# Moving the output projection, residual and layer-norm stage half a batch later, and splitting the softmax normalisation into per-pair pieces

A Trainium2 kernel in raw Bass, reviewed for correctness before it was run.

## The reference

~~~python
import numpy as np
import jax
import jax.numpy as jnp
def _softmax(x, axis=-1):
    return jax.nn.softmax(x, axis=axis)
def _gelu(x):
    return jax.nn.gelu(x, approximate=True)
def _silu(x):
    return jax.nn.silu(x)
def _sigmoid(x):
    return jax.nn.sigmoid(x)
def _layernorm(x, axis=-1, eps=1e-05):
    m = jnp.mean(x, axis=axis, keepdims=True)
    v = jnp.var(x, axis=axis, keepdims=True)
    return (x - m) / jnp.sqrt(v + eps)
def _scatter_add(tgt, idx, src, axis=0):
    return tgt.at[idx].add(src)
def _segment_sum(src, seg, n):
    return jax.ops.segment_sum(src, seg, n)
kernel_name = 'mk_xattn_seq_d2_seqx_r4_6c12bf'
def setup_inputs(seed: int=0):
    np.random.seed(seed)
    _w = jnp.asarray
    def _rec_inputs():
        import jax
        import jax.numpy as jnp
        _rk = jax.random.key(seed)
        x = -0.000125 + 0.9999 * jax.random.normal(jax.random.fold_in(_rk, 1), (16, 128, 1024), jnp.float32)
        _lenS = 128 - jax.random.randint(jax.random.fold_in(_rk, 7), (16,), 0, max(1, 128 // 4) + 1, jnp.int32)
        _lenS2 = 128 - jax.random.randint(jax.random.fold_in(_rk, 8), (16,), 0, max(1, 128 // 4) + 1, jnp.int32)
        _ctx_4096P = jax.random.normal(jax.random.fold_in(_rk, 11), (16, 16, 1024), jnp.float32)
        _ctx_4096c = jax.random.dirichlet(jax.random.fold_in(_rk, 511), 0.3 * jnp.ones((16,), jnp.float32), (16, 128))
        _ctx_4096t = jnp.einsum('bsk,bkd->bsd', _ctx_4096c, _ctx_4096P)
        _ctx_4096t = _ctx_4096t * jax.lax.rsqrt(jnp.mean(jnp.square(_ctx_4096t)) + 1e-12) * 0.953939
        ctx_4096 = -1.52775e-05 + 0.999936 * (_ctx_4096t + 0.3 * jax.random.normal(jax.random.fold_in(_rk, 611), (16, 128, 1024), jnp.float32))
        _validS = jnp.arange(128)[None, :] < _lenS[:, None]
        _validS2 = jnp.arange(128)[None, :] < _lenS2[:, None]
        _causal = jnp.tril(jnp.ones((128, 128), dtype=bool))
        mask_Bx1x4096_ff1 = jnp.where(jnp.ones((16, 1, 1024), dtype=bool), 1.0, 0.0).astype(jnp.float32)
        return (x, ctx_4096, mask_Bx1x4096_ff1)
    x, ctx_4096, mask_Bx1x4096_ff1 = _rec_inputs()
    def _L0_xattn_setup():
        import jax, jax.numpy as jnp
        import numpy as np
        B, C, N, H = (16, 128, 1024, 8)
        key = jax.random.key(seed)
        ks = jax.random.split(key, 10)
        s = 0.02
        return {'rgb_emb': jax.random.normal(ks[0], (B, C, N), jnp.float32), 'geo_emb': jax.random.normal(ks[1], (B, C, N), jnp.float32), 'wq_rgb': jax.random.normal(ks[2], (C, C), jnp.float32) * s, 'wk_rgb': jax.random.normal(ks[3], (C, C), jnp.float32) * s, 'wv_rgb': jax.random.normal(ks[4], (C, C), jnp.float32) * s, 'wq_point': jax.random.normal(ks[5], (C, C), jnp.float32) * s, 'wk_point': jax.random.normal(ks[6], (C, C), jnp.float32) * s, 'wv_point': jax.random.normal(ks[7], (C, C), jnp.float32) * s, 'proj_r2p': jax.random.normal(ks[8], (C, C), jnp.float32) * s, 'proj_p2r': jax.random.normal(ks[9], (C, C), jnp.float32) * s}
    _L0_xattn_all = _L0_xattn_setup()
    _L0_xattn_in = {k: v for k, v in _L0_xattn_all.items() if k in ('wq_rgb', 'wk_rgb', 'wv_rgb', 'wq_point', 'wk_point', 'wv_point', 'proj_r2p', 'proj_p2r')}
    del _L0_xattn_all
    def _L1_xattn_setup():
        import jax, jax.numpy as jnp
        import numpy as np
        NUM_HEADS = 8
        CHUNK = 64
        EPS = 1e-05
        NEG = -1000000000.0
        def _chunk_attn(q, k, v, masks, W_in, b_in, W_out, b_out):
            N, C, T = q.shape
            H, Dh = (NUM_HEADS, C // NUM_HEADS)
            nc = T // CHUNK
            Wq, Wk, Wv = jnp.split(W_in, 3, axis=0)
            bq, bk, bv = jnp.split(b_in, 3, axis=0)
            def proj(t, W, b):
                t = t.transpose(0, 2, 1) @ W.T + b
                return t.reshape(N, nc, CHUNK, H, Dh)
            qh = proj(q, Wq, bq)
            kh = proj(k, Wk, bk)
            vh = proj(v, Wv, bv)
            scale = 1.0 / jnp.sqrt(jnp.asarray(Dh, q.dtype))
            scores = jnp.einsum('bnqhd,bnkhd->bnhqk', qh, kh) * scale
            km = masks[:, 0, :].reshape(N, nc, CHUNK)
            scores = scores + jnp.where(km[:, :, None, None, :] > 0, 0.0, NEG)
            attn = jax.nn.softmax(scores, axis=-1)
            out = jnp.einsum('bnhqk,bnkhd->bnqhd', attn, vh).reshape(N, T, C)
            out = out @ W_out.T + b_out
            out = out.transpose(0, 2, 1) * masks
            return out
        key = jax.random.key(seed)
        ks = jax.random.split(key, 8)
        N, C, T = (4, 128, 1024)
        x = jax.random.normal(ks[0], (N, C, T), dtype=jnp.float32)
        q = jax.random.normal(ks[1], (N, C, T), dtype=jnp.float32)
        k = jax.random.normal(ks[2], (N, C, T), dtype=jnp.float32)
        v = jax.random.normal(ks[3], (N, C, T), dtype=jnp.float32)
        masks = jnp.ones((N, 1, T), dtype=jnp.float32)
        s = 1.0 / np.sqrt(C)
        W_in = jax.random.normal(ks[4], (3 * C, C), dtype=jnp.float32) * s
        b_in = jnp.zeros((3 * C,), dtype=jnp.float32)
        W_out = jax.random.normal(ks[5], (C, C), dtype=jnp.float32) * s
        b_out = jnp.zeros((C,), dtype=jnp.float32)
        return {'x': x, 'q': q, 'k': k, 'v': v, 'masks': masks, 'W_in': W_in, 'b_in': b_in, 'W_out': W_out, 'b_out': b_out}
    _L1_xattn_all = _L1_xattn_setup()
    _L1_xattn_in = {k: v for k, v in _L1_xattn_all.items() if k in ('W_in', 'b_in', 'W_out', 'b_out')}
    del _L1_xattn_all
    return {'x': x, 'ctx_4096': ctx_4096, 'mask_Bx1x4096_ff1': mask_Bx1x4096_ff1, 'L0_xattn_wq_rgb': _L0_xattn_in['wq_rgb'], 'L0_xattn_wk_rgb': _L0_xattn_in['wk_rgb'], 'L0_xattn_wv_rgb': _L0_xattn_in['wv_rgb'], 'L0_xattn_wq_point': _L0_xattn_in['wq_point'], 'L0_xattn_wk_point': _L0_xattn_in['wk_point'], 'L0_xattn_wv_point': _L0_xattn_in['wv_point'], 'L0_xattn_proj_r2p': _L0_xattn_in['proj_r2p'], 'L0_xattn_proj_p2r': _L0_xattn_in['proj_p2r'], 'L1_xattn_W_in': _L1_xattn_in['W_in'], 'L1_xattn_b_in': _L1_xattn_in['b_in'], 'L1_xattn_W_out': _L1_xattn_in['W_out'], 'L1_xattn_b_out': _L1_xattn_in['b_out']}
def reference(x, ctx_4096, mask_Bx1x4096_ff1, L0_xattn_wq_rgb, L0_xattn_wk_rgb, L0_xattn_wv_rgb, L0_xattn_wq_point, L0_xattn_wk_point, L0_xattn_wv_point, L0_xattn_proj_r2p, L0_xattn_proj_p2r, L1_xattn_W_in, L1_xattn_b_in, L1_xattn_W_out, L1_xattn_b_out):
    import jax
    import jax.numpy as jnp
    def _L0_xattn_ref(rgb_emb, geo_emb, wq_rgb, wk_rgb, wv_rgb, wq_point, wk_point, wv_point, proj_r2p, proj_p2r):
        import jax, jax.numpy as jnp
        import numpy as np
        B, C, N, H = (16, 128, 1024, 8)
        rgb = jnp.transpose(rgb_emb, (0, 2, 1))
        geo = jnp.transpose(geo_emb, (0, 2, 1))
        b, n, c = rgb.shape
        d = c // H
        scale = d ** (-0.5)
        def heads(x, w):
            return (x @ w.T).reshape(b, n, H, d).transpose(0, 2, 1, 3)
        def xca(q, k, v):
            attn = jax.nn.softmax(jnp.einsum('bhni,bhnj->bhij', q, k) * scale, axis=-1)
            out = jnp.einsum('bhnd,bhde->bhne', v, attn)
            return out.transpose(0, 2, 1, 3).reshape(b, n, c)
        res_p2r = xca(heads(rgb, wq_rgb), heads(geo, wk_point), heads(geo, wv_point)) @ proj_p2r.T
        res_r2p = xca(heads(geo, wq_point), heads(rgb, wk_rgb), heads(rgb, wv_rgb)) @ proj_r2p.T
        rgb_att = jnp.transpose(rgb + res_p2r, (0, 2, 1))
        geo_att = jnp.transpose(geo + res_r2p, (0, 2, 1))
        return rgb_att + geo_att
    def _L1_xattn_ref(x, q, k, v, masks, W_in, b_in, W_out, b_out):
        import jax, jax.numpy as jnp
        import numpy as np
        NUM_HEADS = 8
        CHUNK = 64
        EPS = 1e-05
        NEG = -1000000000.0
        def _chunk_attn(q, k, v, masks, W_in, b_in, W_out, b_out):
            N, C, T = q.shape
            H, Dh = (NUM_HEADS, C // NUM_HEADS)
            nc = T // CHUNK
            Wq, Wk, Wv = jnp.split(W_in, 3, axis=0)
            bq, bk, bv = jnp.split(b_in, 3, axis=0)
            def proj(t, W, b):
                t = t.transpose(0, 2, 1) @ W.T + b
                return t.reshape(N, nc, CHUNK, H, Dh)
            qh = proj(q, Wq, bq)
            kh = proj(k, Wk, bk)
            vh = proj(v, Wv, bv)
            scale = 1.0 / jnp.sqrt(jnp.asarray(Dh, q.dtype))
            scores = jnp.einsum('bnqhd,bnkhd->bnhqk', qh, kh) * scale
            km = masks[:, 0, :].reshape(N, nc, CHUNK)
            scores = scores + jnp.where(km[:, :, None, None, :] > 0, 0.0, NEG)
            attn = jax.nn.softmax(scores, axis=-1)
            out = jnp.einsum('bnhqk,bnkhd->bnqhd', attn, vh).reshape(N, T, C)
            out = out @ W_out.T + b_out
            out = out.transpose(0, 2, 1) * masks
            return out
        out = _chunk_attn(q, k, v, masks, W_in, b_in, W_out, b_out) + x
        mu = jnp.mean(out, axis=2, keepdims=True)
        var = jnp.mean(jnp.square(out - mu), axis=2, keepdims=True)
        return (out - mu) * jax.lax.rsqrt(var + EPS)
    x = _L0_xattn_ref(x, ctx_4096, L0_xattn_wq_rgb, L0_xattn_wk_rgb, L0_xattn_wv_rgb, L0_xattn_wq_point, L0_xattn_wk_point, L0_xattn_wv_point, L0_xattn_proj_r2p, L0_xattn_proj_p2r)
    x = _L1_xattn_ref(x, ctx_4096, ctx_4096, ctx_4096, mask_Bx1x4096_ff1, L1_xattn_W_in, L1_xattn_b_in, L1_xattn_W_out, L1_xattn_b_out)
    return x
_drawn_inputs = setup_inputs
def setup_inputs(seed=0):
    import zlib
    import numpy as np
    out = dict(_drawn_inputs(seed))
    spreads = {'L1_xattn_b_in': (0.0, 0.572), 'L1_xattn_b_out': (0.0, 0.8)}
    factors = {'L0_xattn_wq_rgb': 8.0,
     'L0_xattn_wk_rgb': 8.0,
     'L0_xattn_wv_rgb': 5.906,
     'L0_xattn_wq_point': 8.0,
     'L0_xattn_wk_point': 8.0,
     'L0_xattn_wv_point': 6.357,
     'L0_xattn_proj_r2p': 5.729,
     'L0_xattn_proj_p2r': 6.144}
    for name, (base, spread) in spreads.items():
        noise = np.random.default_rng([zlib.crc32(name.encode()), seed]).standard_normal(out[name].shape)
        drawn = base * np.exp(spread * noise) if base else spread * noise
        out[name] = jnp.asarray(drawn.astype(out[name].dtype))
    for name, factor in factors.items():
        out[name] = (out[name] * factor).astype(out[name].dtype)
    return out
~~~

## The kernel before

This version passed the check below.

~~~python
from contextlib import ExitStack
import concourse.bass as bass
from concourse import mybir
B, C, T, H = 16, 128, 1024, 8
D = C // H
CH = 64
PR = 2 * CH
NP = T // PR
HALF = T // 2
SCALE = float(D) ** -0.5
NEG = -1.0e9
PTS = 2
OFF = -1.0e30
EPS = 1e-5
F32 = mybir.dt.float32
BF16 = mybir.dt.bfloat16
ALU = mybir.AluOpType
ACT = mybir.ActivationFunctionType
AX_X = mybir.AxisListType.X
TAIL = ["wo0", "wo1"]
FRONT = ["k0", "k1", "q0", "q1", "M", "V0", "A", "V1", "S", "QA", "PM", "y0", "y1"]
PLACE = {0: ["k0", "k1"], 1: ["q0", "q1"], 2: ["M", "V0"], 3: ["A", "V1"], 4: ["S"], 5: ["QA"],
         6: ["PM"], 7: ["y0", "y1"]}
USES = len(TAIL) + len(FRONT)
def program(nc, x, g, xT, gT, mask, mask_ck, w_l0, w_v, w_qkv, wo, b_col, b_v, consts,
            indicator, out):
    with ExitStack() as ctx:
        def sb(name, shape, dt=F32):
            return ctx.enter_context(nc.sbuf_tensor(name, shape, dt))
        def ps(name):
            return ctx.enter_context(nc.psum_tensor(name, [C, HALF], F32))
        def sem(name):
            return ctx.enter_context(nc.semaphore(name))
        X = sb("X", [C, 2, T])
        G = sb("G", [C, 2, T])
        XT = sb("XT", [C, T])
        GT = sb("GT", [C, T])
        mrow = sb("mrow", [2, NP, CH])
        WL0 = sb("WL0", [C, 6, C])
        WV = sb("WV", [C, 2, C])
        WQKV = sb("WQKV", [C, 3, C])
        WOZ = sb("WOZ", [C, 4, C])
        bcol = sb("bcol", [C, 4])
        bv = sb("bv", [C, C])
        ident = sb("ident", [C, C])
        onesbd = sb("onesbd", [C, 2, D])
        offb = sb("offb", [C, C])
        i2b = sb("i2b", [C, CH], BF16)
        indb = sb("indb", [2, C], BF16)
        nb = sb("nb", [C, B * NP])
        halfneg = sb("halfneg", [C, 1])
        epsc = sb("epsc", [C, 1])
        carrier = sb("carrier", [C, 1])
        Msb = sb("Msb", [C, C])
        Asb = sb("Asb", [C, 2, C])
        Ssb = sb("Ssb", [C, 2, C])
        nmx0 = sb("nmx0", [C, 2])
        E0 = sb("E0", [C, 2, C])
        sum0 = sb("sum0", [C, 2])
        rs0 = sb("rs0", [C, 2])
        ET = sb("ET", [C, 2, C])
        QAsb = sb("QAsb", [C, 2, C])
        WY = sb("WY", [C, 2, C])
        Y = sb("Y", [C, 2, T])
        qs = sb("qs", [C, T])
        qb = sb("qb", [C, 2, T], BF16)
        ks = sb("ks", [C, 2, T])
        kb = sb("kb", [C, T], BF16)
        Qz0, Qz1 = sb("Qz0", [C, H, T]), sb("Qz1", [C, H, T])
        Kz0, Kz1 = sb("Kz0", [C, H, T], BF16), sb("Kz1", [C, H, T], BF16)
        Qz, Kz = [Qz0, Qz1], [Kz0, Kz1]
        Vz = sb("Vz", [C, 2, NP, H, 2, D])
        mbias = sb("mbias", [2, 2, NP, CH], BF16)
        nmx = sb("nmx", [C, 2, H], BF16)
        mex = sb("mex", [C, 2, H, CH], BF16)
        bones = sb("bones", [C, 2, CH], BF16)
        PT = sb("PT", [C, PTS, HALF])
        den = sb("den", [C, HALF])
        On = sb("On", [C, 2, NP, 2, CH])
        R = sb("R", [C, T])
        maskb = sb("maskb", [C, T])
        stats = sb("stats", [C, 2, 6])
        mv = sb("mv", [C, 2])
        ve = sb("ve", [C, 1])
        rstd = sb("rstd", [C, 1])
        misc = [ps("misc0"), ps("misc1")]
        MX = [ps("mx0"), ps("mx1")]
        SC = [ps("sc0"), ps("sc1")]
        PVb, DN = ps("pv"), ps("dn")
        consts_in = sem("consts_in")
        setup = sem("setup")
        setup_pool = sem("setup_pool")
        setup_act = sem("setup_act")
        zeroed_pool, zeroed_dve = sem("zeroed_pool"), sem("zeroed_dve")
        maskb_in = sem("maskb_in")
        turned_in = sem("turned_in")
        loaded = [sem("loaded0"), sem("loaded1")]
        misc_ready = [sem("misc_ready0"), sem("misc_ready1")]
        misc_out = [sem("misc_out0"), sem("misc_out1")]
        l0_max, l0_exp, l0_turned = sem("l0_max"), sem("l0_exp"), sem("l0_turned")
        cast_k, cast_q = sem("cast_k"), sem("cast_q")
        q_spread = [sem("q_spread0"), sem("q_spread1")]
        k_spread = [sem("k_spread0"), sem("k_spread1")]
        mbias_ready = sem("mbias_ready")
        mx_ready, mx_taken, m_ready = sem("mx_ready"), sem("mx_taken"), sem("m_ready")
        sc_ready, exp_done = sem("sc_ready"), sem("exp_done")
        pv_done = sem("pv_done")
        den_out, raw_out = sem("den_out"), sem("raw_out")
        rden_done, norm_done = sem("rden_done"), sem("norm_done")
        added = sem("added")
        stats_done, aggr_done, ve_done, rstd_done = sem("stats_done"), sem("aggr_done"), sem("ve_done"), sem("rstd_done")
        normed = sem("normed")
        stored = sem("stored")
        NCONST = 11 + 16
        class At:
            def __init__(self, i, par):
                self.i, self.par = i, par
            def b(self, shift=0):
                return self.i * 2 + (self.par + shift)
            def first(self, shift=0):
                return isinstance(self.i, int) and self.b(shift) < 0
        def past(eng, s, at, per, shift, extra):
            if isinstance(at.i, int) and per * at.b(shift) + extra <= 0:
                return
            eng.wait_ge(s, at.i * (2 * per) + (per * (at.par + shift) + extra))
        def use(at, name):
            if at is None:
                n = FRONT.index(name)
                return n % 2, n // 2, 0
            n = USES * (at.par + 1) - 4 + (TAIL + FRONT).index(name)
            if at is LAST:
                n -= len(FRONT)
            return n % 2, n // 2, at.i * USES
        def wait_use(eng, sems, at, name, back):
            bank, turn, base = use(at, name)
            if isinstance(base, int) and base + turn + back <= 0:
                return
            eng.wait_ge(sems[bank], base + (turn + back))
        def take(eng, at, name):
            wait_use(eng, misc_ready, at, name, 1)
            return misc[use(at, name)[0]]
        def put(eng, at, name):
            wait_use(eng, misc_out, at, name, 0)
            return misc[use(at, name)[0]]
        def evicted(eng, at, name):
            wait_use(eng, misc_out, at, name, 1)
        def out_sem(at, name):
            return misc_out[use(at, name)[0]]
        def ready_sem(at, name):
            return misc_ready[use(at, name)[0]]
        START = At(-1, 1)
        def fr(at):
            return None if at is START else at
        def nxt(at):
            return (at.par + 1) % 2
        def batches(eng, body):
            body(START)
            body(At(0, 0))
            body(At(0, 1))
            with eng.Fori(1, B // 2 - 1) as i:
                body(At(i, 0))
                body(At(i, 1))
            body(At(B // 2 - 1, 0))
            body(At(B // 2 - 1, 1))
            body(None)
        def has_front(at):
            return at is START or not (isinstance(at.i, int) and at.b() == B - 1)
        def following(at):
            return At(at.i, 1) if at.par == 0 else At(at.i + 1, 0)
        LAST = At(B // 2, 0)
        def wait_spread(eng, sems, at, shift=0):
            par = (at.par + shift) % 2
            turn = (at.par + shift - par) // 2
            eng.wait_ge(sems[par], at.i * (16 * H) + 16 * H * (turn + 1))
        def wait_loaded(eng, at, shift):
            par = (at.par + shift) % 2
            turn = (at.par + shift - par) // 2
            eng.wait_ge(loaded[par], at.i * 32 + 32 * (turn + 1))
        block = ctx.enter_context(nc.Block())
        @block.sync
        def _(sp):
            def load(par, b):
                for dst, src in ((G, g), (X, x)):
                    sp.dma_start(dst[:, par, :], src[b]).then_inc(loaded[par], 16)
            def load_turned(b):
                for dst, src in ((XT, xT), (GT, gT)):
                    sp.dma_start(dst[:], src[b].rearrange("(p t) c -> p (t c)", t=T // C)).then_inc(turned_in, 16)
                sp.dma_start(mrow[:], mask[b].rearrange("o (p c k) -> (o c) p k", c=2, k=CH)).then_inc(turned_in, 16)
            def load_mask(b):
                sp.dma_start(maskb[:], mask[b].to_broadcast([C, T])).then_inc(maskb_in, 16)
            sp.dma_start(WL0[:], w_l0.rearrange("p (a c) -> p a c", c=C)).then_inc(consts_in, 16)
            load_turned(0)
            load(0, 0)
            for dst, src in ((WV, w_v.rearrange("p (a c) -> p a c", c=C)), (WQKV, w_qkv.rearrange("p (a c) -> p a c", c=C)),
                             (bcol[:, 0:3], b_col), (ident, consts[:, 0:C]),
                             (onesbd, consts[:, C:C + 2 * D].rearrange("p (c d) -> p c d", c=2)),
                             (Asb[:, 0, 0:CH], consts[:, 160:160 + CH]), (offb, consts[:, 224:224 + C]),
                             (nb, mask_ck), (Msb[0:2, :], indicator)):
                sp.dma_start(dst if dst.__class__ is bass.AP else dst[:], src).then_inc(consts_in, 16)
            sp.dma_start(bv[:], b_v.to_broadcast([C, C])).then_inc(consts_in, 16)
            sp.wait_ge(setup_pool, 1)
            for c in range(2):
                for hh in range(2):
                    for gg in range(4):
                        sp.dma_start(WOZ[32 * gg + D * c:32 * gg + D * c + D, 2 * c + hh, :],
                                     wo[D * (4 * hh + gg):D * (4 * hh + gg) + D, :]).then_inc(consts_in, 16)
            load_mask(0)
            load(1, 1)
            def body(at):
                if at is None:
                    at = LAST
                par, n = at.par, nxt(at)
                more = not (at is LAST or isinstance(at.i, int) and at.b(2) >= B)
                if at is not START and more:
                    wait_use(sp, misc_ready, at, "k0", 1)
                    load(par, at.b(2))
                if at is START:
                    sp.wait_ge(zeroed_pool, 2)
                elif at.first(-1):
                    sp.wait_ge(zeroed_dve, 2)
                if at is not LAST and has_front(at):
                    past(sp, cast_k, at, 2, 1, 2)
                    for h in range(H):
                        sp.dma_start(Kz[n][D * h:D * h + D, h, :], kb[D * h:D * h + D, :]).then_inc(k_spread[n], 16)
                    evicted(sp, fr(at), "q1")
                    for h in range(H):
                        sp.dma_start(Qz[n][D * h:D * h + D, h, :], qs[D * h:D * h + D, :]).then_inc(q_spread[n], 16)
                if at is not START and not at.first(-1):
                    past(sp, normed, at, 1, -1, 1)
                    sp.dma_start(out[at.b(-1)], R[:]).then_inc(stored, 16)
                    if at is not LAST:
                        load_mask(at.b())
                if more:
                    evicted(sp, fr(at), "S")
                    load_turned(at.b(2))
            batches(sp, body)
            sp.wait_ge(stored, 16 * B)
        @block.gpsimd
        def _(pool):
            pool.memset(WOZ[:], 0.0).then_inc(setup_pool, 1)
            pool.memset(Vz[:], 0.0).then_inc(setup_pool, 1)
            pool.memset(halfneg[:], -0.5).then_inc(setup_pool, 1)
            pool.memset(epsc[:], EPS).then_inc(setup_pool, 1)
            pool.memset(Kz0[:], 0.0).then_inc(zeroed_pool, 1)
            pool.memset(Qz0[:], 0.0).then_inc(zeroed_pool, 1)
            pool.wait_ge(setup_pool, 4)
            pool.wait_ge(setup, 4)
            def spread_max(at, p):
                n = NP * at.par + p
                past(pool, mx_taken, at, NP, 0, p + 1)
                past(pool, sc_ready, at, NP, 0, p - 1)
                nc.gpsimd.tensor_tensor(mex[:, n % 2], nmx[:, n % 2, :, None].to_broadcast([C, H, CH]),
                                        i2b[:, None, :].to_broadcast([C, H, CH]), ALU.mult).then_inc(m_ready, 1)
            def tail(at):
                evicted(pool, at, "wo0")
                evicted(pool, at, "wo1")
                nc.gpsimd.tensor_tensor(R[:], R[:], Y[:, nxt(at), :], ALU.add).then_inc(added, 1)
            def root(at):
                past(pool, aggr_done, at, 1, 0, 0)
                nc.gpsimd.tensor_tensor(ve[:], mv[:, 1:2], epsc[:], ALU.add).then_inc(ve_done, 1)
                past(pool, ve_done, at, 1, 0, 0)
                nc.gpsimd.tensor_tensor(rstd[:], ve[:], halfneg[:], ALU.pow).then_inc(rstd_done, 1)
            def body(at):
                if at is START:
                    spread_max(At(0, 0), 0)
                    return
                if at is None:
                    tail(LAST)
                    root(LAST)
                    return
                more = has_front(at)
                for p in range(NP):
                    if p + 1 < NP:
                        spread_max(at, p + 1)
                    elif more:
                        spread_max(following(at), 0)
                    if p == 1 and not at.first(-1):
                        tail(at)
                    if p == 3 and not at.first(-1):
                        root(at)
            batches(pool, body)
        @block.scalar
        def _(act):
            act.wait_ge(consts_in, 16 * NCONST)
            nc.scalar.mul(bcol[:, 3:4], bcol[:, 0:1], SCALE).then_inc(setup_act, 1)
            act.wait_ge(setup, 4)
            act.wait_ge(setup_act, 1)
            def front(at, name):
                n, a = nxt(at), fr(at)
                if name == "M":
                    src = take(act, a, name)
                    nc.scalar.copy(Msb[:], src[:, 0:C]).then_inc(out_sem(a, name), 1)
                if name == "A":
                    src = take(act, a, name)
                    nc.scalar.copy(Asb[:], src[:, 0:2 * C].rearrange("p (a c) -> p a c", a=2)).then_inc(out_sem(a, name), 1)
                if name == "S":
                    past(act, l0_max, at, 1, 1, 1)
                    for d in range(2):
                        nc.scalar.activation(E0[:, d, :], Ssb[:, d, :], ACT.Exp, bias=nmx0[:, d:d + 1],
                                             accum_out=sum0[:, d:d + 1]).then_inc(l0_exp, 1)
                if name == "QA":
                    src = take(act, a, name)
                    past(act, l0_turned, at, 2, 1, 2)
                    for d in range(2):
                        ins = nc.scalar.mul(QAsb[:, d, :], src[:, d * C:d * C + C], rs0[:, d:d + 1])
                    ins.then_inc(out_sem(a, name), 1)
                if name in ("y0", "y1"):
                    j = int(name[1])
                    src = take(act, a, name)
                    if j == 0:
                        past(act, added, at, 1, 0, 0)
                    nc.scalar.copy(Y[:, n, HALF * j:HALF * j + HALF], src[:]).then_inc(out_sem(a, name), 1)
                if name in ("q0", "q1"):
                    j = int(name[1])
                    src = take(act, a, name)
                    if j == 0:
                        past(act, mx_ready, at, NP, 0, 0)
                        past(act, sc_ready, at, NP, 0, 0)
                        if at is not START:
                            wait_spread(act, q_spread, at)
                    cols = slice(HALF * j, HALF * j + HALF)
                    nc.scalar.activation(qb[:, n, cols], src[:], ACT.Identity, bias=bcol[:, 3:4],
                                         scale=SCALE).then_inc(cast_q, 1)
                    nc.scalar.activation(qs[:, cols], src[:], ACT.Identity, bias=bcol[:, 3:4],
                                         scale=SCALE).then_inc(out_sem(a, name), 1)
                if name in ("k0", "k1"):
                    j = int(name[1])
                    src = take(act, a, name)
                    if j == 0:
                        past(act, sc_ready, at, NP, 0, 0)
                        past(act, mx_ready, at, NP, 0, 0)
                        if at is not START:
                            wait_spread(act, k_spread, at)
                    cols = slice(HALF * j, HALF * j + HALF)
                    nc.scalar.activation(kb[:, cols], src[:], ACT.Identity, bias=bcol[:, 1:2]).then_inc(cast_k, 1)
                    nc.scalar.activation(ks[:, n, cols], src[:], ACT.Identity,
                                         bias=bcol[:, 1:2]).then_inc(out_sem(a, name), 1)
            def body(at):
                if at is None:
                    return
                if at is START:
                    for name in FRONT:
                        front(at, name)
                    return
                for p in range(NP):
                    past(act, sc_ready, at, NP, 0, p + 1)
                    past(act, pv_done, at, NP, 0, p - 1)
                    exp_pair(at, p)
                    if p == 4:
                        sums(at, 0)
                    if has_front(at):
                        for name in PLACE[p]:
                            front(at, name)
                sums(at, 1)
            def sums(at, j):
                past(act, pv_done, at, NP, 0, 4 * j + 4)
                past(act, norm_done, at, 2, 0, j)
                nc.scalar.copy(den[:], DN[:]).then_inc(den_out, 1)
                nc.scalar.copy(On[:, at.par, 4 * j:4 * j + 4].rearrange("p n a q -> p (n a q)"),
                               PVb[:]).then_inc(raw_out, 1)
            def exp_pair(at, p):
                n = NP * at.par + p
                col = nb[:, bass.ds(at.i * (2 * NP) + n, 1)] if not isinstance(at.i, int) else nb[:, 2 * NP * at.i + n:2 * NP * at.i + n + 1]
                nc.scalar.activation(PT[:, n % PTS, :], SC[n % 2][:], ACT.Exp, bias=col).then_inc(exp_done, 1)
            batches(act, body)
        @block.vector
        def _(dve):
            dve.wait_ge(consts_in, 16 * NCONST)
            dve.tensor_scalar(nb[:], nb[:], 0.0, NEG, ALU.is_le, ALU.mult).then_inc(setup, 1)
            dve.tensor_copy(i2b[:], Asb[:, 0, 0:CH]).then_inc(setup, 1)
            dve.tensor_copy(bones[:], onesbd[:, :, 0, None].to_broadcast([C, 2, CH])).then_inc(setup, 1)
            dve.tensor_copy(indb[:], Msb[0:2, :]).then_inc(setup, 1)
            dve.wait_ge(setup, 4)
            dve.wait_ge(setup_pool, 4)
            def tail(at):
                o = (at.par + 1) % 2
                past(dve, stored, at, 16, -1, 0)
                for c in range(2):
                    src = take(dve, at, f"wo{c}")
                    if c == 0:
                        past(dve, maskb_in, at, 16, 0, 0)
                    m = maskb[:].rearrange("p (n c k) -> p n c k", c=2, k=CH)[:, :, c, :]
                    r = R[:].rearrange("p (n c k) -> p n c k", c=2, k=CH)[:, :, c, :]
                    s = src[:].rearrange("p (n k) -> p n k", k=CH)
                    nc.vector.scalar_tensor_tensor(out=r, in0=s, scalar=bcol[:, 2:3], in1=m, op0=ALU.add,
                                                   op1=ALU.mult).then_inc(out_sem(at, f"wo{c}"), 1)
            def norm(at):
                past(dve, added, at, 1, 0, 0)
                for j in range(2):
                    nc.vector.bn_stats(stats[:, j, :], R[:, HALF * j:HALF * j + HALF]).then_inc(stats_done, 1)
                past(dve, stats_done, at, 2, 0, 0)
                nc.vector.memset(carrier[:], 0.0)
                nc.vector.bn_aggr(mv[:], stats[:].rearrange("p a s -> p (a s)")).then_inc(aggr_done, 1)
            def scale_out(at):
                past(dve, rstd_done, at, 1, 0, 0)
                nc.vector.tensor_scalar(R[:], R[:], mv[:, 0:1], rstd[:, 0:1], ALU.subtract,
                                        ALU.mult).then_inc(normed, 1)
            def mask_rows(at):
                past(dve, turned_in, at, 48, 1, 48)
                past(dve, mx_ready, at, NP, 0, 0)
                nc.vector.tensor_scalar(mbias[:, nxt(at)], mrow[:], 0.0, NEG, ALU.is_le,
                                        ALU.mult).then_inc(mbias_ready, 1)
            def front(at, name):
                n, a = nxt(at), fr(at)
                if name == "S":
                    src = take(dve, a, name)
                    nc.vector.scalar_tensor_tensor(
                        out=Ssb[:], in0=src[:, 0:2 * C].rearrange("p (a c) -> p a c", a=2), scalar=SCALE,
                        in1=offb[:, None, :].to_broadcast([C, 2, C]), op0=ALU.mult, op1=ALU.add).then_inc(out_sem(a, name), 1)
                    evicted(dve, a, name)
                    nc.vector.tensor_reduce(nmx0[:], Ssb[:], AX_X, ALU.max, negate=True).then_inc(l0_max, 1)
                if name == "QA":
                    past(dve, l0_exp, at, 2, 1, 2)
                    nc.vector.reciprocal(rs0[:], sum0[:]).then_inc(l0_turned, 1)
                    nc.vector.transpose(ET[:].rearrange("p a c -> p (a c)"), E0[:].rearrange("p a c -> p (a c)")).then_inc(l0_turned, 1)
                if name == "PM":
                    src = take(dve, a, name)
                    nc.vector.tensor_tensor(WY[:], src[:, 0:2 * C].rearrange("p (a c) -> p a c", a=2),
                                            ident[:, None, :].to_broadcast([C, 2, C]), ALU.add).then_inc(out_sem(a, name), 1)
                if name in ("V0", "V1"):
                    j = int(name[1])
                    src = take(dve, a, name)
                    past(dve, pv_done, at, NP, 0, 0)
                    for c in range(2):
                        rows = slice(CH * c, CH * c + CH)
                        o = Vz[rows, n, 4 * j:4 * j + 4, :, c, :]
                        s = src[rows, :].rearrange("p (n h d) -> p n h d", n=4, d=D)
                        bias = bv[rows, :].rearrange("p (h d) -> p h d", d=D)[:, None].to_broadcast([CH, 4, H, D])
                        ins = nc.vector.tensor_tensor(o, s, bias, ALU.add)
                    ins.then_inc(out_sem(a, name), 1)
            def maxima(at, p):
                n = NP * at.par + p
                past(dve, mx_ready, at, NP, 0, p + 1)
                past(dve, m_ready, at, NP, 0, p - 1)
                nc.vector.tensor_reduce(nmx[:, n % 2, :], MX[n % 2][:].rearrange("p (h k) -> p h k", h=H), AX_X,
                                        ALU.max, negate=True).then_inc(mx_taken, 1)
            def normalise(at, j):
                past(dve, den_out, at, 2, 0, j + 1)
                nc.vector.reciprocal(den[:], den[:]).then_inc(rden_done, 1)
                past(dve, rden_done, at, 2, 0, j + 1)
                past(dve, raw_out, at, 2, 0, j + 1)
                o = On[:, at.par, 4 * j:4 * j + 4].rearrange("p n a q -> p (n a q)")
                nc.vector.tensor_tensor(o, o, den[:], ALU.mult).then_inc(norm_done, 1)
            def body(at):
                if at is START:
                    mask_rows(at)
                    for name in FRONT:
                        front(at, name)
                    maxima(At(0, 0), 0)
                    nc.vector.memset(Kz1[:], 0.0).then_inc(zeroed_dve, 1)
                    nc.vector.memset(Qz1[:], 0.0).then_inc(zeroed_dve, 1)
                    return
                if at is None:
                    tail(LAST)
                    norm(LAST)
                    scale_out(LAST)
                    return
                more = has_front(at)
                for p in range(NP):
                    if p + 1 < NP:
                        maxima(at, p + 1)
                    elif more:
                        maxima(following(at), 0)
                    if p == 4:
                        normalise(at, 0)
                    if p == 0:
                        if not at.first(-1):
                            tail(at)
                        if more:
                            mask_rows(at)
                    if p == 2 and not at.first(-1):
                        norm(at)
                    if p == 4 and not at.first(-1):
                        scale_out(at)
                    if more:
                        for name in PLACE[p]:
                            front(at, name)
                normalise(at, 1)
            batches(dve, body)
        @block.tensor
        def _(pe):
            pe.wait_ge(consts_in, 16 * NCONST)
            pe.wait_ge(setup, 4)
            pe.wait_ge(setup_pool, 4)
            def front(at, name):
                n, a = nxt(at), fr(at)
                if name == "M":
                    past(pe, turned_in, at, 48, 1, 48)
                if name == "k0":
                    wait_loaded(pe, at, 1)
                dst = put(pe, a, name)
                if name == "M":
                    for t in range(T // C):
                        ins = pe.matmul(dst[:, 0:C], XT[:, C * t:C * t + C], GT[:, C * t:C * t + C],
                                        start=(t == 0), stop=(t == T // C - 1))
                if name == "A":
                    evicted(pe, a, "M")
                    ins = pe.matmul(dst[:, 0:2 * C], Msb[:], WL0[:, 0:2, :], start=True, stop=True)
                if name == "S":
                    evicted(pe, a, "A")
                    pe.matmul(dst[:, 0:C], Asb[:, 0, :], WL0[:, 2, :], start=True, stop=True)
                    ins = pe.matmul(dst[:, C:2 * C], WL0[:, 3, :], Asb[:, 1, :], start=True, stop=True)
                if name == "QA":
                    past(pe, l0_turned, at, 2, 1, 2)
                    pe.matmul(dst[:, 0:C], ET[:, 0, :], WL0[:, 4, :], start=True, stop=True)
                    ins = pe.matmul(dst[:, C:2 * C], ET[:, 1, :], WL0[:, 5, :], start=True, stop=True)
                if name == "PM":
                    evicted(pe, a, "QA")
                    pe.matmul(dst[:, 0:C], WV[:, 0, :], QAsb[:, 0, :], start=True, stop=True)
                    ins = pe.matmul(dst[:, C:2 * C], WV[:, 1, :], QAsb[:, 1, :], start=True, stop=True)
                if name in ("y0", "y1"):
                    evicted(pe, a, "PM")
                    cols = slice(HALF * int(name[1]), HALF * int(name[1]) + HALF)
                    pe.matmul(dst[:], WY[:, 0, :], G[:, n, cols], start=True, stop=False)
                    ins = pe.matmul(dst[:], WY[:, 1, :], X[:, n, cols], start=False, stop=True)
                if name in ("q0", "q1"):
                    cols = slice(HALF * int(name[1]), HALF * int(name[1]) + HALF)
                    ins = pe.matmul(dst[:], WQKV[:, 0, :], G[:, n, cols], start=True, stop=True)
                if name in ("k0", "k1"):
                    cols = slice(HALF * int(name[1]), HALF * int(name[1]) + HALF)
                    ins = pe.matmul(dst[:], WQKV[:, 1, :], G[:, n, cols], start=True, stop=True)
                if name in ("V0", "V1"):
                    for t in range(4):
                        c0 = HALF * int(name[1]) + C * t
                        ins = pe.matmul(dst[:, C * t:C * t + C], G[:, n, c0:c0 + C], WQKV[:, 2, :], start=True, stop=True)
                ins.then_inc(ready_sem(a, name), 1)
            def max_scores(at, p):
                n, par = NP * at.par + p, at.par
                if p == 0:
                    wait_spread(pe, k_spread, at)
                    past(pe, cast_q, at, 2, 0, 2)
                    past(pe, mbias_ready, at, 1, 0, 1)
                past(pe, mx_taken, at, NP, 0, p - 1)
                dst = MX[n % 2]
                for c in range(2):
                    cols = slice(PR * p + CH * c, PR * p + CH * c + CH)
                    pe.matmul(dst[CH * c:CH * c + CH, :], qb[:, par, cols], Kz[par][:, :, cols], start=True,
                              stop=False, skip_group_check=True)
                pe.matmul(dst[:], indb[:], mbias[:, par, p, None, :].to_broadcast([2, H, CH]), start=False, stop=True,
                          skip_group_check=True).then_inc(mx_ready, 1)
            def scores(at, p):
                n, par = NP * at.par + p, at.par
                if p == 0:
                    wait_spread(pe, q_spread, at)
                past(pe, exp_done, at, NP, 0, p - 1)
                dst = SC[n % 2]
                for c in range(2):
                    cols = slice(PR * p + CH * c, PR * p + CH * c + CH)
                    pe.matmul(dst[CH * c:CH * c + CH, :], ks[:, par, cols], Qz[par][:, :, cols], start=True,
                              stop=False, skip_group_check=True)
                past(pe, m_ready, at, NP, 0, p + 1)
                pe.matmul(dst[:], bones[:].rearrange("p c k -> p (c k)"), mex[:, n % 2].rearrange("p h q -> p (h q)"),
                          start=False, stop=True, skip_group_check=True).then_inc(sc_ready, 1)
            def outputs(at, p):
                n, par = NP * at.par + p, at.par
                past(pe, exp_done, at, NP, 0, p + 1)
                if p % 4 == 0:
                    past(pe, raw_out, at, 2, 0, p // 4)
                for h in range(H):
                    gg, hh = h % 4, h // 4
                    c0 = PR * (p % 4) + CH * hh
                    pe.matmul(PVb[32 * gg:32 * gg + 32, c0:c0 + CH], Vz[:, par, p, h].rearrange("p c d -> p (c d)"),
                              PT[:, n % PTS, CH * h:CH * h + CH], start=True, stop=True, tile_position=(0, 32 * gg))
                for gg in range(4):
                    rhs = PT[:, n % PTS, :].rearrange("p (a g q) -> p a g q", a=2, g=4)[:, :, gg, :]
                    ins = pe.matmul(DN[32 * gg:32 * gg + 32, PR * (p % 4):PR * (p % 4) + PR],
                                    onesbd[:].rearrange("p c d -> p (c d)"), rhs, start=True, stop=True,
                                    tile_position=(0, 32 * gg))
                ins.then_inc(pv_done, 1)
            def tail(at):
                o = (at.par + 1) % 2
                for c in range(2):
                    dst = put(pe, at, f"wo{c}")
                    if c == 0:
                        past(pe, norm_done, at, 2, 0, 0)
                    for hh in range(2):
                        ins = pe.matmul(dst[:], WOZ[:, 2 * c + hh, :], On[:, o, :, hh, :], start=(hh == 0), stop=(hh == 1))
                    ins.then_inc(ready_sem(at, f"wo{c}"), 1)
            def body(at):
                if at is START:
                    for name in FRONT:
                        front(at, name)
                    max_scores(At(0, 0), 0)
                    return
                if at is None:
                    tail(LAST)
                    return
                more = has_front(at)
                for p in range(NP):
                    scores(at, p)
                    if p + 1 < NP:
                        max_scores(at, p + 1)
                    elif more:
                        max_scores(following(at), 0)
                    if p:
                        outputs(at, p - 1)
                    if p == 0 and not at.first(-1):
                        tail(at)
                    if more:
                        for name in PLACE[p]:
                            front(at, name)
                outputs(at, NP - 1)
            batches(pe, body)
def kernel(**inputs):
    import numpy as np
    import concourse.bacc as bacc
    from concourse.bass_utils import run_bass_kernel_spmd
    a = {n: np.asarray(v) for n, v in inputs.items()}
    x, g, mask = a["x"], a["ctx_4096"], a["mask_Bx1x4096_ff1"]
    w = {n[len("L0_xattn_"):]: v for n, v in a.items() if n.startswith("L0_xattn_")}
    b_in = a["L1_xattn_b_in"]
    row = np.arange(C)
    consts = np.zeros((C, 224 + C), np.float32)
    consts[:, 0:C] = np.eye(C)
    consts[:, C:C + 2 * D] = row[:, None] // CH == np.arange(2 * D)[None, :] // D
    consts[:, 160:160 + CH] = row[:, None] % CH == np.arange(CH)[None, :]
    consts[:, 224:224 + C] = np.where(row[:, None] // D == row[None, :] // D, 0.0, OFF)
    indicator = (np.arange(2)[:, None] == row[None, :] // CH).astype(np.float32)
    arrays = {
        "x_in": x, "g_in": g, "xT_in": x.transpose(0, 2, 1), "gT_in": g.transpose(0, 2, 1), "mask_in": mask,
        "mask_ck_in": mask.reshape(B, NP, PR).transpose(2, 0, 1).reshape(PR, B * NP),
        "w_l0_in": np.concatenate([w["wq_rgb"].T, w["wk_rgb"].T, w["wk_point"].T, w["wq_point"].T,
                                   w["proj_p2r"].T, w["proj_r2p"].T], axis=1),
        "w_v_in": np.concatenate([w["wv_point"], w["wv_rgb"]], axis=1),
        "w_qkv_in": a["L1_xattn_W_in"].T, "wo_in": a["L1_xattn_W_out"].T,
        "b_col_in": np.stack([b_in[0:C], b_in[C:2 * C], a["L1_xattn_b_out"]], axis=1),
        "b_v_in": b_in[2 * C:3 * C].reshape(1, C), "consts_in": consts, "indicator_in": indicator,
    }
    arrays = {n: np.ascontiguousarray(v) for n, v in arrays.items()}
    nc = bacc.Bacc("TRN2", target_bir_lowering=False, num_devices=1)
    args = [nc.dram_tensor(n, v.shape, mybir.dt.from_np(v.dtype), kind="ExternalInput").ap() for n, v in arrays.items()]
    args.append(nc.dram_tensor("y_out", (B, C, T), F32, kind="ExternalOutput").ap())
    program(nc, *args)
    r = run_bass_kernel_spmd(nc, [arrays], core_ids=[0])
    return r.results[0]["y_out"]
~~~

## The change

The change smooths Vector-engine work across a batch. Each half-batch reciprocal and multiply becomes four 128-column pieces, one per step `p`, and the second half runs in steps 0 to 3 of the next batch. The output projection therefore moves to `TAIL_AT = 4`, with the residual add, statistics, root and final scaling in the steps after it. One list, `ORDER`, now drives the numbering of the two shared PSUM banks, and the sync queue prefetches the transposed inputs before it waits for the later store.

~~~diff
--- before.py
+++ after.py
@@ -16,13 +16,15 @@
 BF16 = mybir.dt.bfloat16
 ALU = mybir.AluOpType
 ACT = mybir.ActivationFunctionType
 AX_X = mybir.AxisListType.X
-TAIL = ["wo0", "wo1"]
-FRONT = ["k0", "k1", "q0", "q1", "M", "V0", "A", "V1", "S", "QA", "PM", "y0", "y1"]
+ORDER = ["k0", "k1", "q0", "q1", "M", "V0", "A", "V1", "wo0", "wo1", "S", "QA", "PM", "y0", "y1"]
+TAIL = ORDER[8:10]
+FRONT = ORDER[:8] + ORDER[10:]
 PLACE = {0: ["k0", "k1"], 1: ["q0", "q1"], 2: ["M", "V0"], 3: ["A", "V1"], 4: ["S"], 5: ["QA"],
          6: ["PM"], 7: ["y0", "y1"]}
-USES = len(TAIL) + len(FRONT)
+TAIL_AT = 4
+USES = len(ORDER)
 def program(nc, x, g, xT, gT, mask, mask_ck, w_l0, w_v, w_qkv, wo, b_col, b_v, consts,
             indicator, out):
     with ExitStack() as ctx:
         def sb(name, shape, dt=F32):
@@ -123,15 +125,22 @@
             if isinstance(at.i, int) and per * at.b(shift) + extra <= 0:
                 return
             eng.wait_ge(s, at.i * (2 * per) + (per * (at.par + shift) + extra))
         def use(at, name):
+            front, tail, base = len(FRONT), len(TAIL), 0
             if at is None:
                 n = FRONT.index(name)
-                return n % 2, n // 2, 0
-            n = USES * (at.par + 1) - 4 + (TAIL + FRONT).index(name)
-            if at is LAST:
-                n -= len(FRONT)
-            return n % 2, n // 2, at.i * USES
+            elif not isinstance(at.i, int):
+                n, base = 2 * front - USES + USES * at.par + ORDER.index(name), at.i * USES
+            elif at.b() == 0:
+                n = front + FRONT.index(name)
+            else:
+                n = 2 * front + USES * (at.b() - 1)
+                if at.b() >= B - 1:
+                    n += TAIL.index(name) - (front if at.b() == B else 0)
+                else:
+                    n += ORDER.index(name)
+            return n % 2, n // 2, base
         def wait_use(eng, sems, at, name, back):
             bank, turn, base = use(at, name)
             if isinstance(base, int) and base + turn + back <= 0:
                 return
@@ -224,16 +233,16 @@
                         sp.dma_start(Kz[n][D * h:D * h + D, h, :], kb[D * h:D * h + D, :]).then_inc(k_spread[n], 16)
                     evicted(sp, fr(at), "q1")
                     for h in range(H):
                         sp.dma_start(Qz[n][D * h:D * h + D, h, :], qs[D * h:D * h + D, :]).then_inc(q_spread[n], 16)
+                if more:
+                    evicted(sp, fr(at), "S")
+                    load_turned(at.b(2))
                 if at is not START and not at.first(-1):
                     past(sp, normed, at, 1, -1, 1)
                     sp.dma_start(out[at.b(-1)], R[:]).then_inc(stored, 16)
                     if at is not LAST:
                         load_mask(at.b())
-                if more:
-                    evicted(sp, fr(at), "S")
-                    load_turned(at.b(2))
             batches(sp, body)
             sp.wait_ge(stored, 16 * B)
         @block.gpsimd
         def _(pool):
@@ -273,11 +282,11 @@
                     if p + 1 < NP:
                         spread_max(at, p + 1)
                     elif more:
                         spread_max(following(at), 0)
-                    if p == 1 and not at.first(-1):
+                    if p == TAIL_AT + 1 and not at.first(-1):
                         tail(at)
-                    if p == 3 and not at.first(-1):
+                    if p == TAIL_AT + 2 and not at.first(-1):
                         root(at)
             batches(pool, body)
         @block.scalar
         def _(act):
@@ -353,9 +362,9 @@
                             front(at, name)
                 sums(at, 1)
             def sums(at, j):
                 past(act, pv_done, at, NP, 0, 4 * j + 4)
-                past(act, norm_done, at, 2, 0, j)
+                past(act, norm_done, at, NP, 0, 4 * j)
                 nc.scalar.copy(den[:], DN[:]).then_inc(den_out, 1)
                 nc.scalar.copy(On[:, at.par, 4 * j:4 * j + 4].rearrange("p n a q -> p (n a q)"),
                                PVb[:]).then_inc(raw_out, 1)
             def exp_pair(at, p):
@@ -434,14 +443,20 @@
                 past(dve, m_ready, at, NP, 0, p - 1)
                 nc.vector.tensor_reduce(nmx[:, n % 2, :], MX[n % 2][:].rearrange("p (h k) -> p h k", h=H), AX_X,
                                         ALU.max, negate=True).then_inc(mx_taken, 1)
             def normalise(at, j):
-                past(dve, den_out, at, 2, 0, j + 1)
-                nc.vector.reciprocal(den[:], den[:]).then_inc(rden_done, 1)
-                past(dve, rden_done, at, 2, 0, j + 1)
-                past(dve, raw_out, at, 2, 0, j + 1)
-                o = On[:, at.par, 4 * j:4 * j + 4].rearrange("p n a q -> p (n a q)")
-                nc.vector.tensor_tensor(o, o, den[:], ALU.mult).then_inc(norm_done, 1)
+                half, part = j // 4, j % 4
+                cols = slice(PR * part, PR * part + PR)
+                if part == 0:
+                    past(dve, den_out, at, 2, 0, half + 1)
+                nc.vector.reciprocal(den[:, cols], den[:, cols]).then_inc(rden_done, 1)
+                if part == 0:
+                    past(dve, raw_out, at, 2, 0, half + 1)
+                past(dve, rden_done, at, NP, 0, j + 1)
+                o = On[:, at.par % 2, j].rearrange("p a q -> p (a q)")
+                nc.vector.tensor_tensor(o, o, den[:, cols], ALU.mult).then_inc(norm_done, 1)
+            def before(at):
+                return At(at.i, 0) if at.par == 1 else At(at.i + (-1), 1)
             def body(at):
                 if at is START:
                     mask_rows(at)
                     for name in FRONT:
@@ -450,8 +465,10 @@
                     nc.vector.memset(Kz1[:], 0.0).then_inc(zeroed_dve, 1)
                     nc.vector.memset(Qz1[:], 0.0).then_inc(zeroed_dve, 1)
                     return
                 if at is None:
+                    for j in range(4, NP):
+                        normalise(before(LAST), j)
                     tail(LAST)
                     norm(LAST)
                     scale_out(LAST)
                     return
@@ -460,23 +477,24 @@
                     if p + 1 < NP:
                         maxima(at, p + 1)
                     elif more:
                         maxima(following(at), 0)
-                    if p == 4:
-                        normalise(at, 0)
-                    if p == 0:
-                        if not at.first(-1):
+                    if p == 0 and more:
+                        mask_rows(at)
+                    if p >= 4:
+                        normalise(at, p - 4)
+                    elif not at.first(-1):
+                        normalise(before(at), p + 4)
+                    if not at.first(-1):
+                        if p == TAIL_AT:
                             tail(at)
-                        if more:
-                            mask_rows(at)
-                    if p == 2 and not at.first(-1):
-                        norm(at)
-                    if p == 4 and not at.first(-1):
-                        scale_out(at)
+                        if p == TAIL_AT + 2:
+                            norm(at)
+                        if p == TAIL_AT + 3:
+                            scale_out(at)
                     if more:
                         for name in PLACE[p]:
                             front(at, name)
-                normalise(at, 1)
             batches(dve, body)
         @block.tensor
         def _(pe):
             pe.wait_ge(consts_in, 16 * NCONST)
@@ -571,9 +589,9 @@
                 o = (at.par + 1) % 2
                 for c in range(2):
                     dst = put(pe, at, f"wo{c}")
                     if c == 0:
-                        past(pe, norm_done, at, 2, 0, 0)
+                        past(pe, norm_done, at, NP, 0, 0)
                     for hh in range(2):
                         ins = pe.matmul(dst[:], WOZ[:, 2 * c + hh, :], On[:, o, :, hh, :], start=(hh == 0), stop=(hh == 1))
                     ins.then_inc(ready_sem(at, f"wo{c}"), 1)
             def body(at):
@@ -593,9 +611,9 @@
                     elif more:
                         max_scores(following(at), 0)
                     if p:
                         outputs(at, p - 1)
-                    if p == 0 and not at.first(-1):
+                    if p == TAIL_AT and not at.first(-1):
                         tail(at)
                     if more:
                         for name in PLACE[p]:
                             front(at, name)
~~~

## The check

The check is the build for the chip, then a run in the instruction-level simulator with its race detector on. The run must end, and the outputs must be finite and agree with the reference within bounds. The ways it can end:

A. it passes
B. a data race: two accesses to the same memory (SBUF, PSUM or DRAM) that nothing orders, a PSUM bank conflict among them
C. a semaphore race: a wait that different increments can meet, or an increment or clear that is not ordered with a wait and can change what the wait sees
D. deadlock or hang: instructions wait on each other for ever, whether the build finds the cycle, the simulator stops, or the run times out
E. NaN or inf turns up in an output or on the way
F. wrong values: finite, but they differ from the reference by more than the check allows
G. a read of memory that was never written or still holds another tile's data, or an access out of bounds
H. the build refuses the kernel: no space, an operand or instruction that the hardware rules do not allow, or a check of the builder such as low-precision accumulation
I. the chip stops the program with an error

## The review, before the run

Notation: b is the batch index, with LAST as b = 16.

**Numbering of the misc banks (`use`).** START takes uses 0–12 and batch 0 takes 13–25. Batch b from 1 to 14 starts at 26 + 15(b−1).
- In the loop, `2 * front - USES + USES * at.par` gives 11 + 15·par + 30i, the same number. 30i is even, so the bank is fixed and `base = 15i` is the right turn offset.
- Batch 14 ends at 235, batch 15 uses 236–237, and LAST gives 26 + 225 − 13 = 238–239. There is no gap or overlap.
- PE emits wo0 and wo1 at p = 4 before `S`, which matches `ORDER`.
- Each `put` waits for the bank's previous eviction, so increments of `misc_out` from ACT and DVE stay totally ordered.

**`den`.** It is a single buffer.
- `sums(b,0)` waits `norm_done` ≥ 8b, which is pieces 4–7 of b−1, done in DVE steps 0–3 of b.
- `sums(b,1)` waits ≥ 8b+4, which is pieces 0–3, done in steps 4–7.
- There are eight increments per batch, and every `norm_done` and `rden_done` wait was rescaled to `NP`.
- The in-place reciprocal is followed by a wait on `rden_done` ≥ 8b+j+1. The Trainium skill's VectorE page asks for such a wait on a same-engine read after write.

**`On`.** It is double-buffered by batch.
- PE `tail(b)` reads slot (b−1)%2 after `norm_done` ≥ 8b.
- ACT next overwrites that slot in `sums(b+1,0)`, after `pv_done` ≥ 8(b+1)+4. PE issues that increment well after `tail(b)`.
- Piece j is `On[:, par, j]`, 128 columns, and it matches `den[:, PR*part:...]`. Both follow the PV/DN layout of `PR * (p % 4)`.

**`before(at)`.** For par 0 in the loop it is i−1 with par 1. The `den_out` wait becomes 4(i−1)+4 = 4i, which is 2(2i−1)+2. The first i is 1, so nothing goes negative. `following` already uses a compound index, and negative constants already occur in `at.b(-1)`.

**R, Y and maskb.**
- DVE `tail(b)` waits `stored` ≥ 16(b−1) and `maskb_in` ≥ 16b. SP issues both in body b−1 after `scale_out(b-1)`.
- Pool adds at p = 5 after both wo evictions. `norm` at p = 6 waits `added`, `root` at Pool p = 6 waits `aggr_done`, and `scale_out` at p = 7 waits `rstd_done`.
- ACT overwrites Y at p = 7 after `added` ≥ b.

**Deadlock, the place that deserves the least trust.**
- DVE p = 4 runs `normalise(b,0)` and needs `sums(b,0)`. That needs `pv_done` 8b+4 from `outputs(b,3)`, which PE issues before its tail, and `norm_done` 8b from DVE p = 3. There is no cycle.
- The PE tail needs only `norm_done` 8b and the evictions of A and V1 from p = 3. S then needs wo0 evicted by the DVE tail, which precedes DVE's take of S.
- DVE p = 6 waits for Pool's p = 5 add. Pool reaches it after `spread_max(b,6)`, fed by DVE p = 5. `spread_max(b,7)` precedes `root` on Pool, and `maxima(b,7)` precedes `norm` on DVE.
- DVE p = 0 of b waits for `sums(b-1,1)`, which needs `outputs(b-1,7)` and pieces 0–3 of b−1. All of these are earlier.

**SP order.** `load_turned(b+2)` after S(b) cannot depend on this batch's store. Of SP's stores and mask loads, S needs none later than those of body b−1. DVE runs `mask_rows(b)` before it evicts S, and PE runs M before S, so `mrow`, `XT` and `GT` are free. K and Q spreads still precede the `normed` wait, so PE's `max_scores(b+1,0)` is not starved.

**End.** LAST normalises pieces 4–7 of batch 15 (`den_out` 32), and PE waits for 128 = 8·16. Sixteen stores meet the final wait of 256.

**PV/DN banks.** They are still guarded by `raw_out` and `pv_done`. No new PSUM operand, dtype or allocation appears. The arithmetic is unchanged apart from being cut by columns.

Chances: A 88%, B 3%, C 2%, D 3%, E 0.5%, F 2%, G 0.5%, H 1%, I 0%.
Forecast: A

## The result

The version passed the check.

## Which parts matter

Each of these was run through the same check:

- the change without its part at lines 228 to 235 (from `if at is not START and not at.first(-1):`) of the kernel before: passed the check

## Why

The version passed, so the orderings below held under the build and the race detector. They come from reading the code. The one removal run concerns only the sync-queue order. Batch `b` is the count that `at.b()` returns.

**Bank numbering.** `START` takes uses 0–12. Batch 0 has no tail and takes 13–25, and batch `b` from 1 to 14 starts at 26 + 15(b−1). The loop form `2 * front - USES + USES * at.par` plus 30i gives the same numbers, and 30i is even, so the bank is known at build time.

The tail now sits inside `ORDER`, which makes the branch `elif at.b() == 0` necessary. Had batch 0 used the loop form, its `k0` would get 11, the number of `START`'s `y0`, instead of 13. Both are bank 1, so ACT's `take` would be met by the older matmul and ACT could read the bank too early (not run). For `S` the two numberings agree again at 21, so only the eight uses before the tail would be wrong.

**Eight norm counts per batch.** `normalise` now adds eight to `norm_done` per batch, and every wait on it uses `NP`.
- ACT's `past(act, norm_done, at, NP, 0, 4 * j)` lets `den` be overwritten only after the previous half's four pieces.
- PE's `past(pe, norm_done, at, NP, 0, 0)` waits for 8b, all eight pieces of batch b−1.

Keeping the old factor of 2 in either place would pass the wait early. ACT could then overwrite `den` before its pieces are done, or PE could read `On` before it is fully normalised (not run).

**The half that crosses a batch.** Steps 0–3 of batch `b` call `normalise(before(at), p + 4)`. Its first wait is `den_out` ≥ 2(b−1)+2 = 2b. `LAST` runs pieces 4–7 of batch 15 before its tail, and PE's tail waits for 128 = 8·16. Dropping that final loop would leave PE waiting for 128 with only 124 increments (not run).

**Reuse of `On`.** PE's tail in batch `b` reads slot (b−1)%2. ACT next writes that slot in `sums` of batch b+1, after `pv_done` ≥ 8(b+1)+4, an increment PE issues after that tail.

**Progress at step 4.**
- In PE order, `outputs(at, 3)` precedes `tail(at)`, which precedes `S`.
- In DVE order, `normalise(at, 0)` precedes `tail(at)`, which precedes `S`.
- ACT's first `sums` needs `outputs(at, 3)` and the pieces that DVE finished in steps 0–3.

Each waiter therefore depends on work that stands earlier in the holder's stream. The residual add, statistics, root and scaling follow at steps 5, 6, 6 and 7. Between its add and `root`, Pool runs `spread_max(at, 7)`, which needs the `maxima` that DVE issues ahead of `norm` and the `sc_ready` that PE issues in step 5.

**Sync queue.** The run with `load_turned` left behind the store also passed, so its new place is not needed for correctness. The old order is free of a cycle because DVE runs `scale_out` in step 7, before the next batch's `mask_rows` waits on `turned_in`.

The new order is safe because `evicted(sp, fr(at), "S")` comes after PE's `M` and DVE's `mask_rows`, the readers of `XT`, `GT` and `mrow`. `mask_rows` has also waited for 48(b+2), so the earlier set has fully landed before another is issued on the same semaphore.

**Not settled.** No run isolates the numbering, the `NP` rescaling or the value of `TAIL_AT`. No timing is shown, so neither the gain of the pieces nor that of the earlier prefetch is established.

## On a chip

The pass says nothing of speed, and no chip run is shown. The ordering relies on semaphores and on each engine's program order; it includes the wait on `rden_done` between the in-place reciprocal and the multiply. The Trainium skill's page "VectorE: DVE Perf Modes" reports that a same-engine read after write without such a wait can return stale data on trn2.

## The review in hindsight

The review was right. Two steps decided it. The first was the recount of `use` for every kind of batch: "START takes uses 0–12 and batch 0 takes 13–25", through to "LAST gives 26 + 225 − 13 = 238–239". The second was checking the rescaled waits against eight increments per batch, including the end: "PE waits for 128 = 8·16".

It named the deadlock as the place of least trust and closed it by placing each waiter behind earlier work of the holder. The pass agrees.

Its paragraph on the sync order argues only that the new place is safe. The old place also works, as the removal run shows; the review made no claim about that.

## What to carry to other kernels

When one step is split into pieces, recount its semaphore and rescale every wait on it, on all engines, to the new number per trip. When work moves to another place in a trip, recompute the numbering of shared buffers separately for the first, the looped and the last trips, since trips that lack a part can break a single formula. Then place each new wait in code order against its holder. A reordering that rides along may not be needed for correctness: here the version without it passed too.
